# A change to a kernel

A Trainium2 kernel in Tile. Each change is traced through the code before it is run; then its result is given, and at the end why.

## The inputs

From the reference program:

~~~python
kernel_name = 'mk_metaformer_d2_conv_nchw128_0a6681'
~~~

The reference program's inputs, by name, type and shape:

~~~text
x: float32 [2, 128, 64, 64]
L0_conv_b1_offw: float32 [2, 128, 1, 1]
L0_conv_b1_offb: float32 [2]
L0_conv_b1_modw: float32 [1, 128, 1, 1]
L0_conv_b1_modb: float32 [1]
L0_conv_b1_regw: float32 [256, 128, 1, 1]
L0_conv_b1_gng: float32 [256]
L0_conv_b1_gnb: float32 [256]
L0_conv_b2_offw: float32 [2, 128, 1, 1]
L0_conv_b2_offb: float32 [2]
L0_conv_b2_modw: float32 [1, 128, 1, 1]
L0_conv_b2_modb: float32 [1]
L0_conv_b2_regw: float32 [256, 128, 1, 1]
L0_conv_b2_gng: float32 [256]
L0_conv_b2_gnb: float32 [256]
L0_conv_b3_offw: float32 [18, 128, 3, 3]
L0_conv_b3_offb: float32 [18]
L0_conv_b3_modw: float32 [9, 128, 3, 3]
L0_conv_b3_modb: float32 [9]
L0_conv_b3_regw: float32 [256, 128, 3, 3]
L0_conv_b3_gng: float32 [256]
L0_conv_b3_gnb: float32 [256]
L0_conv_b4_offw: float32 [98, 128, 7, 7]
L0_conv_b4_offb: float32 [98]
L0_conv_b4_modw: float32 [49, 128, 7, 7]
L0_conv_b4_modb: float32 [49]
L0_conv_b4_regw: float32 [256, 128, 7, 7]
L0_conv_b4_gng: float32 [256]
L0_conv_b4_gnb: float32 [256]
L0_conv_pool_w: float32 [256, 128, 1, 1]
L0_conv_pool_gng: float32 [256]
L0_conv_pool_gnb: float32 [256]
L0_conv_fuse_w: float32 [128, 1280, 1, 1]
L0_conv_fuse_gng: float32 [128]
L0_conv_fuse_gnb: float32 [128]
L0_ffn_router_w: float32 [128, 8]
L0_ffn_router_b: float32 [8]
L0_ffn_expert_w: float32 [8, 128, 128]
L0_ffn_expert_b: float32 [8, 128]
L1_conv_in_proj_w: float32 [512, 128]
L1_conv_dwconv_w: float32 [512, 1, 5, 5]
L1_conv_conv1d_w: float32 [256, 1, 4]
L1_conv_conv1d_b: float32 [256]
L1_conv_x_proj_w: float32 [40, 256]
L1_conv_dt_proj_w: float32 [256, 8]
L1_conv_dt_proj_b: float32 [256]
L1_conv_A_log: float32 [256, 16]
L1_conv_D: float32 [256]
L1_conv_out_proj_w: float32 [128, 256]
L1_conv_ca_fc1_w: float32 [16, 256]
L1_conv_ca_fc2_w: float32 [256, 16]
L1_conv_sa_conv_w: float32 [1, 2, 7]
L1_ffn_gate_w: float32 [64, 128]
L1_ffn_gate_b: float32 [64]
L1_ffn_weight1: float32 [64, 129, 512]
L1_ffn_weight2: float32 [64, 513, 128]
~~~

## The kernel

This version passes the check below. Parts that the changes do not touch are left out, as marked.

~~~python
import functools
from collections import deque
from contextlib import ExitStack
from itertools import chain
import concourse.bass as bass
import concourse.tile as tile
from concourse import mybir
from concourse._compat import with_exitstack
F32 = mybir.dt.float32
I32 = mybir.dt.int32
AF = mybir.ActivationFunctionType
ALU = mybir.AluOpType
AX = mybir.AxisListType
# ... lines 14 to 16 left out
P = 128
B = 2
C = 128
H = W = 64
N = H * W
NT = N // P
GT = 4
OT = 2
# ... lines 25 to 27 left out
NG = NT // GT
BRANCH = [(1, 0), (1, 0), (3, 1), (7, 3)]
TAPS = [(j, ky, kx, p) for j, (k, p) in enumerate(BRANCH) for ky in range(k) for kx in range(k)]
NTAP = len(TAPS)
FIRST = [0, 1, 2, 11]
NO = 3 * NTAP
TW = H + 3
E0 = 8
E1 = 64
HID = 512
DS = 16
LC = 512
# ... lines 40 to 46 left out
XR, XC = 14, 35
# ... lines 48 to 55 left out
class Env:
    def __init__(self, tc, ctx, d):
        self.tc, self.nc, self.d = tc, tc.nc, d
        cp = ctx.enter_context(tc.tile_pool(name="const", bufs=1))
        nc = self.nc
        self.ident = cp.tile([P, P], F32, name="ident")
# ... lines 62 to 66 left out
        self.zero = cp.tile([P, 512], F32, name="zero")
# ... lines 68 to 74 left out
def token_norm_gen(env, pool, tag, src, dst, eps):
    nc = env.nc
    st = pool.tile([P, GT, 6], F32, name=tag + "_st", tag=tag + "_st")
# ... lines 78 to 89 left out
    for _ in token_norm_gen(*args):
# ... lines 91 to 94 left out
def group_coefs_gen(env, pool, pp, mv, gamma, beta, gm, k, eps, tag):
# ... lines 96 to 98 left out
    ps = pp.tile([P, 2, k], F32, name=tag + "_ps", tag="m")
    nc.vector.tensor_copy(m, mv[:, :, 0])
    nc.tensor.matmul(ps[:, 0, :], gm, m, start=True, stop=True)
    for _ in range(4):
# ... lines 103 to 108 left out
    for _ in range(4):
# ... lines 110 to 119 left out
        self.todo = deque()
# ... lines 121 to 132 left out
def mixed(gens, n):
    todo, live = deque(gens), deque()
    while todo or live:
        if todo and len(live) < n:
            live.append(todo.popleft())
        gen = live.popleft()
        try:
            weight = next(gen)
            live.append(gen)
            yield weight
        except StopIteration:
            pass
def paced(gens, every, most, units):
    todo, live, last, since = deque(gens), deque(), None, every
    while todo or live:
        if todo and (since >= every or not live) and len(live) < most:
            last, since = todo.popleft(), 0
# ... lines 150 to 159 left out
    for _ in mixed(gens, n):
        pass
class L0Conv:
    def __init__(self, env, ctx):
        tc, nc, d = env.tc, env.nc, env.d
        self.env = env
        pool = lambda name, bufs, **kw: ctx.enter_context(tc.tile_pool(name=name, bufs=bufs, **kw))
        wp = pool("l0w", 1)
        self.dp = pool("l0d", 1, space=DRAM)
# ... lines 169 to 180 left out
    def open_offsets(self, pool):
# ... lines 182 to 187 left out
        self.xd = wp.tile([P, 3, XR, XC], F32, name="xd")
# ... lines 189 to 192 left out
        self.sp = pool("l0n", 1)
        self.op = pool("l0o", 1)
    def load_weights(self):
# ... lines 196 to 204 left out
        for r, at in ((0, 0), (2, 26)):
            src = d["wout"][:, at : at + 14, :].rearrange("p (y x) o -> p y x o", y=2)
# ... lines 207 to 210 left out
        base, row = d["c_base"], OT * 2 * NTAP
        for il in range(4):
            own = self.base[il * 32 : (il + 1) * 32]
            at = base.offset + (il % 2) * 2 * NTAP
            load(own[:, 0:2, :], bass.AP(base.tensor, at, [[0, 32], [W * row, 2], [1, NTAP]]))
            at = base.offset + NTAP
# ... lines 217 to 240 left out
        self.env.nc.sync.dma_start(out=self.regw[c], in_=self.env.d["regw"][:, c * CH : (c + 1) * CH, :])
    def zero_table(self, b):
# ... lines 243 to 245 left out
        for y in (0, TW - 2):
            to = flat[y * P * n : (y + 2) * P * n].rearrange("(t p n) -> p t n", t=2, p=P)
            nc.sync.dma_start(out=to, in_=z[:, :n].unsqueeze(1).to_broadcast([P, 2, n]))
        yield
        to = bass.AP(flat.tensor, flat.offset + (2 * TW - 2) * 4 * C, [[TW * 4 * C, H], [4 * C, 4], [1, 4 * C]])
# ... lines 251 to 258 left out
        yield from mixed([self.norm_group(b, g, self.sp, pp, tag, slack=2) for g in range(NG)], 2)
        yield from self.norm_end(b)
    def norm_group(self, b, g, sp, pp, tag, xc=None, xn=None, slack=0):
        env, nc = self.env, self.env.nc
        tab = self.table[b].rearrange("(y x) e -> y x e", x=TW)
        xp = self.xp[b]
        if xc is None:
            xc = sp.tile([P, 512], F32, name=f"xc{g % 2}")
# ... lines 267 to 274 left out
        for _ in range(2 + slack):
# ... lines 276 to 279 left out
        at = self.padc[g % 2][:, :, 3 : 3 + W]
        nc.scalar.copy(at, pb.rearrange("p j (y x) -> p (j y) x", x=W))
        for dy in range(2):
            for dx in range(2):
                q = 2 * dy + dx
                to = tab[2 - dy : 2 - dy + H, 2 - dx : 2 - dx + W, q * C : (q + 1) * C]
                to = to.rearrange("(t two) x c -> two x t c", two=2)
# ... lines 287 to 291 left out
        for _ in range(2 + slack):
# ... lines 293 to 302 left out
    def offset_stream(self, runs, ahead=None):
        nc = self.env.nc
        arith = iter(())
        todo = deque()
        def piece():
            nonlocal arith
            if todo:
                wait, fs = todo[0]
                if wait:
                    todo[0] = wait - 1, fs
# ... lines 313 to 321 left out
        for b, g, dst in runs:
# ... lines 323 to 359 left out
        for _ in arith:
# ... lines 361 to 364 left out
        self.env.nc.sync.dma_start(out=stage, in_=self.xp[b][:, y0 : y0 + XR, :])
# ... lines 366 to 373 left out
    def down(self):
        nc, xd = self.env.nc, self.xd
# ... lines 376 to 380 left out
    def windows(self, name):
# ... lines 382 to 386 left out
        if a == "o":
            src = view(self.xd, k * XR * XC + XC, [(1, n), (2 * XC, r), (1, 32)])
        else:
            src = view(self.yd0 if a == "d" else self.yd1, k * r * XC, [(1, n), (XC, r), (1, 32)])
        self.env.nc.scalar.copy(t, src)
        return t
    def products(self, po, name, wins):
# ... lines 394 to 397 left out
        def weights(u, v):
            if u in MID and v in MID:
                return self.wc[:, MID.index(u), MID.index(v), :]
            if u in MID:
                return self.wb[:, MID.index(u), NOT_MID.index(v), :]
            return self.wa[:, NOT_MID.index(u), (NOT_MID + MID).index(v), :]
        one = (3, "23")
# ... lines 405 to 407 left out
        todo = []
        for i, (m, n, u, v) in enumerate(taps):
            r = rank(u, v)
            at = 33 if r == 0 else 6 if r == 1 and i else 0
# ... lines 412 to 422 left out
    def combine(self, fill, po, run, g, idx, w4, store):
        nc = self.env.nc
        two = lambda ap: ap.unsqueeze(1).to_broadcast([P, 2, NO])
        add = lambda out, x, y: nc.vector.tensor_tensor(out, x, y, ALU.add)
        one = lambda i: po[:, i, :]
# ... lines 428 to 433 left out
        def first():
            run["to"] = self.op.tile([P, OT, NO], F32, name="to")
# ... lines 436 to 450 left out
    def corners(self, y0, py, raw, idx, w4, store):
        nc, sp = self.env.nc, self.op
        yxm = sp.tile([P, 3, OT, NTAP], F32, name="yxm")
        for i, (k, _) in enumerate(BRANCH):
            o, n = 3 * FIRST[i], k * k
            for s in range(3):
                src = raw[:, :, o + s * n : o + (s + 1) * n]
                dst = yxm[:, s, :, FIRST[i] : FIRST[i] + n]
# ... lines 459 to 467 left out
        pos = yxm[:, 0:2, :, :].rearrange("p s j t -> p (s j t)")
# ... lines 469 to 489 left out
        row = sp.tile([P, n], F32, name="row")
# ... lines 491 to 514 left out
    def run(self, build, after):
        env, tc, nc = self.env, self.env.tc, self.env.nc
        pools = lambda ctx: lambda name, bufs, **kw: ctx.enter_context(tc.tile_pool(name=name, bufs=bufs, **kw))
        with ExitStack() as ctx:
# ... lines 519 to 532 left out
            with (
                tc.tile_pool(name="nrm", bufs=3) as sp,
                tc.tile_pool(name="nrmp", bufs=4, space=PSUM) as pp,
            ):
                xs = []
# ... lines 538 to 546 left out
                own = lambda g: xn[:, g % GT, :].rearrange("p (j c) -> p j c", c=C)
# ... lines 548 to 593 left out
            side = ctx.enter_context(tc.tile_pool(name="l0ps", bufs=2, space=PSUM))
# ... lines 595 to 614 left out
    def sample(self, b, g, idx, w4, conv, rest, pace, after):
        env, nc = self.env, self.env.nc
# ... lines 617 to 632 left out
        for br, (k, _) in enumerate(BRANCH):
            for t in range(FIRST[br], FIRST[br] + k * k):
# ... lines 635 to 651 left out
                st = self.stp.tile([P, 512], F32, name="st", bufs=3)
# ... lines 653 to 663 left out
    def product(self, b, g, br, t, st):
        nc = self.env.nc
        self.made[b] += 1
        first, last = t == FIRST[br], t == FIRST[br] + BRANCH[br][0] ** 2 - 1
        if first:
            self.out = [self.p_o.tile([P, 512], F32, name="out") for _ in range(2)]
        for half in range(2):
# ... lines 671 to 687 left out
    def finish(self, b, cp, fp, sp, pp, cs):
        env, nc, d = self.env, self.env.nc, self.env.d
        stats, xm = self.stats[b], self.xm[b]
        ps = lambda shape, name: pp.tile(shape, F32, name=name, tag="m")
# ... lines 692 to 704 left out
        for half in range(2):
# ... lines 706 to 716 left out
        for half in range(2):
# ... lines 718 to 730 left out
        for _ in range(3):
            yield
        held = deque()
        for g in range(nk):
# ... lines 735 to 752 left out
            held.append(functools.partial(nc.vector.bn_stats, fst[:, g, :], fa[:, :cs]))
        for _ in range(2):
            for _ in range(4):
                yield
            held.popleft()()
# ... lines 758 to 765 left out
    def residual(self, b, g, keep, xc, sp):
        nc, cut = self.env.nc, slice(g * 512, (g + 1) * 512)
        nc.sync.dma_start(out=xc, in_=self.env.d["x"][b, :, cut])
        fa = sp.tile([P, 512], F32, name="fa", tag="t", bufs=4)
        nc.sync.dma_start(out=fa, in_=self.fd[b][:, cut])
        for _ in range(3):
# ... lines 772 to 775 left out
        for py in range(2):
            nat = view(xc, py * W, [(2 * W, 4), (2, 32), (1, 2)])
            nc.vector.tensor_tensor(nat, view(fa, py * 256, [(32, 4), (1, 32), (P, 2)]), nat, ALU.add)
        yield
class L0Ffn:
    def __init__(self, env, dp, wp, gp):
        nc, d = env.nc, env.d
        self.env, self.dp, self.gp, self.used = env, dp, gp, 0
# ... lines 784 to 793 left out
    def take(self):
        while self.used > 1:
# ... lines 796 to 799 left out
    def group(self, b, g, residual, norm, x2, sp, pp):
        env, nc = self.env, self.env.nc
        bank = lambda shape, name: pp.tile(shape, F32, name=name, tag="m")
        row = lambda name: sp.tile([P, GT, C], F32, name=name, tag="t", bufs=4)
        xc = sp.tile([P, 512], F32, name="xc", bufs=4)
        yield from residual(b, g, xc, sp)
        yield from self.take()
        pt = bank([P, GT, P], "pt")
        transpose4(nc, env.ident, pt, [xc[:, j * P : (j + 1) * P] for j in range(GT)])
        yield
        xt = row("xt")
        nc.scalar.copy(xt, pt)
# ... lines 812 to 815 left out
        pb = bank([P, GT, P], "pb")
        transpose4(nc, env.ident, pb, [xt[:, j, :] for j in range(GT)])
        yield
        xnt = sp.tile([P, GT, P], F32, name="xnt")
        nc.scalar.copy(xnt, pb)
# ... lines 821 to 823 left out
        pl = bank([P, GT, E0], "pl")
# ... lines 825 to 829 left out
        nc.vector.tensor_tensor(lg, pl, self.rb.unsqueeze(1).to_broadcast([P, GT, E0]), ALU.add)
        self.give()
        s1 = sp.tile([P, GT], F32, name="s1")
        nc.vector.tensor_reduce(s1, lg, AX.X, ALU.max)
        nc.vector.tensor_tensor(lg, lg, s1.unsqueeze(2).to_broadcast([P, GT, E0]), ALU.subtract)
# ... lines 835 to 837 left out
        nc.vector.tensor_reduce(s1, lg, AX.X, ALU.add)
        nc.vector.reciprocal(s1, s1)
        nc.vector.tensor_tensor(lg, lg, s1.unsqueeze(2).to_broadcast([P, GT, E0]), ALU.mult)
        mine = lg.unsqueeze(3).to_broadcast(big)
        other = lg.unsqueeze(2).to_broadcast(big)
        gt = sp.tile(big, F32, name="gt")
        eq = sp.tile(big, F32, name="eq")
        nc.vector.tensor_tensor(gt, other, mine, ALU.is_gt)
        yield
        nc.vector.tensor_tensor(eq, other, mine, ALU.is_equal)
        nc.vector.tensor_tensor(eq, eq, self.tri.unsqueeze(1).to_broadcast(big), ALU.mult)
        nc.vector.tensor_tensor(gt, gt, eq, ALU.add)
        rank = sp.tile([P, GT, E0], F32, name="rank")
        nc.vector.tensor_reduce(rank, gt, AX.X, ALU.add)
# ... lines 852 to 854 left out
        nc.vector.tensor_reduce(s1, gate, AX.X, ALU.add)
        nc.vector.reciprocal(s1, s1)
        nc.vector.tensor_tensor(gate, gate, s1.unsqueeze(2).to_broadcast([P, GT, E0]), ALU.mult)
        yield
        yield from self.take()
        pg = bank([E0, GT, P], "pg")
        for j in range(GT):
            nc.tensor.transpose(pg[:, j, :], gate[:, j, :], env.ident)
        yield
        gtr = sp.tile([E0, 512], F32, name="gtr")
        nc.scalar.copy(gtr, pg.rearrange("e j t -> e (j t)"))
        self.give()
        gd = self.dp.tile([E0, 512], F32, name=f"gd{b}_{g}", tag=f"gd{b}_{g}")
        nc.scalar.dma_start(out=gd, in_=gtr)
        for _ in range(2):
# ... lines 870 to 872 left out
        for _ in range(3):
# ... lines 874 to 881 left out
        for e in range(0, h if not self.gp else 0, 2):
            two = flat.unsqueeze(1).to_broadcast([P, 2, 512])
            nc.vector.tensor_tensor(gb[:, e : e + 2, :], gb[:, e : e + 2, :], two, ALU.mult)
            yield
        yield from self.take()
        po = bank([P, 512], "po")
# ... lines 888 to 894 left out
        nc.vector.tensor_tensor(xc, xc, po, ALU.add)
# ... lines 896 to 898 left out
        pq = bank([P, GT, P], "pq")
        transpose4(nc, env.ident, pq, [xc[:, j * P : (j + 1) * P] for j in range(GT)])
        yield
        xo = row("xo")
        nc.scalar.copy(xo, pq)
        self.give()
        nc.sync.dma_start(out=x2[:, g * GT : (g + 1) * GT, :], in_=xo)
        yield
        yield from norm(b, xo, row("hn"), g, sp, bank, self)
PH, PW = 8, 6
KP = (PH + 4) * (PW + 4)
# ... lines 910 to 947 stand in the diff
        def load(name, shape, src=None):
            t = wp.tile(shape, F32, name="w_" + name)
            nc.sync.dma_start(out=t, in_=d[name] if src is None else src)
            return t
        self.c1w = load("conv1d_w", [P, 2, 4])
        self.c1b = load("conv1d_b", [P, 2])
        self.xpw = load("x_proj_w", [P, 2, 40])
        self.dtb = load("dt_proj_b", [P, 2])
        self.A = load("A_log", [P, 2, DS])
        self.D = load("D", [P, 2])
        self.fc1 = load("ca_fc1_w", [P, 2, 16])
        self.fc2 = load("ca_fc2_w", [16, 256])
        self.saw = load("sa_conv_w", [14, 1])
        yield
        self.sqb = wp.tile([P, len(SQUARES)], F32, name="sqb")
        for i, (_, t, _) in enumerate(SQUARES):
# ... lines 964 to 977 stand in the diff
            yield
    def borders(self, b, hp):
        hs = self.hs[b] = hp.tile([P, NJ, H + 4, PW + 4], F32, name="hs")
        for j in range(NJ):
            self.env.nc.vector.memset(hs[:, j, :, :], 0.0)
            if j % 4 == 3:
                yield
        yield
    def convs(self, b, sp, pp):
        env, nc, d = self.env, self.env.nc, self.env.d
        bank = lambda shape, name: pp.tile(shape, F32, name=name, tag="m")
        held = deque()
        def later(*todo):
            held.append(todo)
            if len(held) > 2:
                for f in held.popleft():
                    f()
        def last():
            while held:
                for f in held.popleft():
                    f()
# ... lines 999 to 1064 stand in the diff
        yield from banks.take()
        pb = bank([P, GT, P], "pb")
        transpose4(nc, env.ident, pb, [hn[:, j, :] for j in range(GT)])
        yield
        pb = pb.rearrange("p j (y x) -> p (j y) x", x=W)
        rows = slice(2 + 8 * g, 10 + 8 * g)
        nc.scalar.copy(
            hs[:, 1:NJ, rows, 0:PW].rearrange("p j y x -> p y j x"),
            pb[:, :, 4:W].rearrange("p y (j x) -> p y j x", x=PW),
        )
        nc.scalar.copy(hs[:, 0, rows, 2:PW], pb[:, :, 0:4])
        banks.give()
        nc.scalar.copy(hs[:, 0 : NJ - 1, rows, PW : PW + 4], hs[:, 1:NJ, rows, 0:4])
        yield
# ... lines 1079 to 1094 stand in the diff
            nc.vector.tensor_reduce(amp[:, half, 0:1], st[:, half, 0, :], AX.X, ALU.add)
            nc.vector.tensor_reduce(amp[:, half, 1:2], st[:, half, 1, :], AX.X, ALU.max)
            nc.vector.tensor_scalar(amp[:, half, 0:1], amp[:, half, 0:1], 1.0 / N, None, ALU.mult)
        yield
        p1 = bank([16, 2], "p1")
        for half in range(2):
            nc.tensor.matmul(p1, self.fc1[:, half, :], amp[:, half, :], start=half == 0, stop=half == 1)
        r1, r2 = one([16, 2], "r1"), one([16, 2], "r2")
        nc.scalar.activation(r1, p1, AF.Sigmoid)
        nc.vector.tensor_tensor(r2, r1, p1, ALU.mult)
        yield
        p2 = bank([P, 2, 2], "p2")
        for half in range(2):
            nc.tensor.matmul(p2[:, half, :], self.fc2[:, half * P : (half + 1) * P], r2, start=True, stop=True)
        ca = one([P, 2], "ca")
        nc.vector.tensor_reduce(ca, p2, AX.X, ALU.add)
# ... lines 1111 to 1117 stand in the diff
            nc.vector.tensor_reduce(zz[:, s, :], zst[:, s, :, :].rearrange("p o s -> p s o"), AX.X, op)
        nc.vector.tensor_scalar(zz[:, 0, :], zz[:, 0, :], 1.0 / 256, None, ALU.mult)
        yield
        att = self.att[b]
        last = W - PW * (NJ - 1)
        for s in range(2):
            img = att[s, 3 : 3 + N].rearrange("(i y x) -> i y x", y=PH, x=W)
            for i in range(NI):
                src = zz[NJ * i : NJ * (i + 1), s, :].rearrange("p (y x) -> p y x", x=PW)
                nc.sync.dma_start(
# ... lines 1128 to 1139 stand in the diff
            nc.sync.dma_start(
                out=sh[7 * s : 7 * s + 7, :],
                in_=bass.AP(att.tensor, att.offset + s * (N + 6) + g * 512, [[1, 7], [1, 512]]),
# ... lines 1143 to 1148 stand in the diff
        nc.scalar.activation(row, pa, AF.Sigmoid)
        nc.sync.dma_start(out=self.sad[b][:, g * 512 : (g + 1) * 512], in_=row)
        yield
    def prepare(self, b, k, sp, pp, res):
# ... lines 1153 to 1170 stand in the diff
        tap = [wk("tap0"), wk("tap1")]
        w1 = lambda half, t: self.w1[b][:, half, t : t + 1]
        for h in halves:
            bias = self.c1b[:, h : h + 1]
            nc.scalar.activation(xs[:, h, :], xc[:, h, 0:LC], AF.Identity, scale=w1(h, 0), bias=bias)
            nc.scalar.mul(tap[h][:, 0, :], xc[:, h, 1 : 1 + LC], w1(h, 1))
            yield
        for t in range(2):
            for h in halves:
                nc.gpsimd.tensor_tensor(xs[:, h, :], xs[:, h, :], tap[h][:, t, :], ALU.add)
                if t == 0:
                    nc.scalar.mul(tap[h][:, 1, :], xc[:, h, 2 : 2 + LC], w1(h, 2))
                yield
        for h in halves:
            nc.gpsimd.tensor_tensor(zz[:, h, :], zz[:, h, :], sa, ALU.mult)
            yield
            u = xs[:, h, :]
            nc.vector.scalar_tensor_tensor(u, xc[:, h, 3 : 3 + LC], w1(h, 3), u, ALU.mult, ALU.add)
        yield from gap(2)
        s1, s2 = wk("sg1"), wk("sg2")
        nc.scalar.activation(s1, xs, AF.Sigmoid)
        nc.scalar.activation(s2, zz, AF.Sigmoid)
        yield from gap(2)
        for h in halves:
            nc.gpsimd.tensor_tensor(xs[:, h, :], xs[:, h, :], s1[:, h, :], ALU.mult)
            yield
        yield
        px = bank([40, LC], "px")
# ... lines 1199 to 1205 stand in the diff
            nc.sync.dma_start(out=bc[:, s, :], in_=xd[8 + s * DS : 8 + (s + 1) * DS, :])
        res.update(bc=bc)
        yield
        v = wk("v")
        pd = []
        for h in halves:
            pd.append(bank([P, LC], "pd"))
            nc.tensor.matmul(pd[h], self.dtw[:, h * P : (h + 1) * P], xd[0:8, :], start=True, stop=True)
            nc.gpsimd.tensor_tensor(zz[:, h, :], zz[:, h, :], s2[:, h, :], ALU.mult)
            yield
        for h in halves:
            nc.scalar.activation(v[:, h, :], pd[h], AF.Identity, bias=self.dtb[:, h : h + 1])
            yield
        e, q = wk("e"), wk("q")
        nc.scalar.activation(e, v, AF.Abs)
        nc.scalar.activation(e, e, AF.Exp, scale=-1.0)
        yield from gap(3)
# ... lines 1223 to 1242 stand in the diff
        res.update(xs=xs, zz=zz, dl=dl, du=du)
    def scan(self, sp, ps, pp, rest, ahead):
        env, nc = self.env, self.env.nc
        states = [sp.tile([P, 2, DS], F32, name=f"state{b}", bufs=1) for b in range(B)]
        for state in states:
            nc.vector.memset(state, 0.0)
        dg = sp.tile([P, 2, P], F32, name="dg", bufs=1)
        for h in range(2):
            nc.vector.tensor_scalar(dg[:, h, :], env.ident, self.D[:, h : h + 1], None, ALU.mult)
        NK = N // LC
# ... lines 1253 to 1256 left out
        for _ in gen:
# ... lines 1258 to 1260 left out
        def drive(u):
            if u < len(units):
                k, n, half = units[u]
                dbs[u] = sp.tile([P, LC], F32, name="db", bufs=AHEAD + 1)
                nc.gpsimd.tensor_tensor(dbs[u], pieces[k]["du"][:, half, :], bcb[u // 2][:, 0, :], ALU.mult)
        def decay(u):
            if u < len(units):
                k, n, half = units[u]
                das[u] = ps.tile([P, LC], F32, name="da", bufs=3)
                dl = pieces[k]["dl"][:, half, :]
                nc.scalar.activation(das[u], dl, AF.Exp, scale=self.A[:, half, n : n + 1])
        def fetch(i):
            for i in range(len(bcb), i + 1):
# ... lines 1274 to 1276 left out
                bcb[i] = sp.tile([P, 2, LC], F32, name="bcb", bufs=BCB)
                nc.sync.dma_start(out=bcb[i], in_=pieces[k]["bc"][n].partition_broadcast(P))
        adds, py = deque(), {}
        def add(k, half, by, what, first, last):
            if first:
                py[k, half] = ps.tile([P, LC], F32, name=f"py{half}", tag=f"py{half}", bufs=1)
            nc.tensor.matmul(py[k, half], by, what, start=first, stop=last)
        def project(k):
            return self.project(k // NK, k % NK, [py.pop((k, h)) for h in range(2)], pieces[k]["zz"], sp, pp)
# ... lines 1286 to 1291 left out
        for u, (k, n, half) in enumerate(units):
            now, i, state = pieces[k], u // 2, states[k // NK]
            if k and n == 1 and half == 0:
                side.todo.appendleft(project(k - 1))
            last = n == DS - 2 and half == 0
            if last and k == NK - 1:
                rest.drain()
            if k + 1 < B * NK and k + 1 not in pieces and (k != NK - 1 or not rest.todo):
# ... lines 1300 to 1305 left out
            s = das.pop(u)
            nc.vector.tensor_tensor_scan(s, s, dbs.pop(u), state[:, half, n : n + 1], ALU.mult, ALU.add)
            if last:
# ... lines 1309 to 1311 left out
            if keep:
                nc.scalar.copy(*keep)
            decay(u + 2)
            sc = sp.tile([P, LC], F32, name="sc", bufs=6)
            nc.vector.tensor_tensor(sc, s, bc[:, 1, :], ALU.mult)
            keep = state[:, half, n : n + 1], s[:, LC - 1 : LC]
            if n == 0 and half == 0:
                adds.extend((u + 3, k, h, dg[:, h, :], now["xs"][:, h, :], True, False) for h in range(2))
            adds.append((u + 2, k, half, env.ident, sc, False, n == DS - 1))
            while adds and adds[0][0] <= u:
                add(*adds.popleft()[1:])
            for _ in range(2 if rest.todo or k != NK - 1 else 4):
                side.step()
            credit += 1
            while credit > 0 and rest.todo:
                credit -= rest.step()
        while adds:
            add(*adds.popleft()[1:])
        for _ in project(B * NK - 1):
            pass
    def project(self, b, k, py, ys, sp, pp):
# ... lines 1333 to 1335 left out
        for half in range(2):
            y = ys[:, half, :]
            nc.vector.tensor_tensor(y, y, py[half], ALU.mult)
# ... lines 1339 to 1356 left out
    def run(self, after, ahead):
        tc = self.env.tc
        with (
            tc.tile_pool(name="scs", bufs=2) as sp,
            tc.tile_pool(name="scp", bufs=2, space=PSUM) as ps,
            tc.tile_pool(name="scm", bufs=3, space=PSUM) as pp,
        ):
# ... lines 1364 to 1369 left out
            self.scan(sp, ps, pp, rest, ahead)
EC = 4
EQ = 16
NHC = HID // P
EARLY = 9
LATE = 4
class L1Ffn:
    def __init__(self, env, ctx):
        self.env, self.ctx = env, ctx
        self.early, self.w1 = None, []
    def fetch(self, pool):
        c = len(self.w1)
        w1 = pool.tile([P, EC, HID], F32, name="wt")
        src = self.env.d["weight1"][c * EC : (c + 1) * EC, 0:C, :].rearrange("e p h -> p e h")
        self.env.nc.sync.dma_start(out=w1, in_=src)
        self.w1.append(w1)
# ... lines 1386 to 1390 left out
    def run(self, x3, out):
        tc, nc, d = self.env.tc, self.env.nc, self.env.d
        env = self.env
        with ExitStack() as ctx:
            wp = ctx.enter_context(tc.tile_pool(name="f1w", bufs=1))
            late = ctx.enter_context(tc.tile_pool(name="f1y", bufs=LATE))
            G = wp.tile([P, N], F32, name="G")
# ... lines 1398 to 1404 left out
            hp = ctx.enter_context(tc.tile_pool(name="f1h", bufs=1))
# ... lines 1406 to 1415 left out
            with (
                tc.tile_pool(name="f1o", bufs=3) as sp,
                tc.tile_pool(name="f1op", bufs=4, space=PSUM) as pp,
# ... lines 1419 to 1432 left out
    def gate(self, x3, G, s1, pd, late):
        env, tc, nc, d = self.env, self.env.tc, self.env.nc, self.env.d
        with (
            tc.tile_pool(name="f1r", bufs=1) as rp,
            tc.tile_pool(name="f1s", bufs=2) as sp,
            tc.tile_pool(name="f1p", bufs=2, space=PSUM) as pp,
        ):
# ... lines 1440 to 1457 left out
            for g in range(NG):
                pl = pp.tile([P, 512], F32, name="pl")
                for b in range(B):
                    dst = xn[:, g * GT : (g + 1) * GT, b, :]
# ... lines 1462 to 1500 left out
            for b in range(B):
                own = slice(b * E1, (b + 1) * E1)
                nc.vector.tensor_copy(rows[own, :], pw[own, b, :])
            nc.tensor.transpose(pd, rows, env.ident)
    def experts(self, hp, pd, ob, w2b, late, then):
        env, tc, nc, d = self.env, self.env.tc, self.env.nc, self.env.d
        K = E1 // EQ
        R = P // EQ
        own = hp.tile([P, E1, P], F32, name="own")
# ... lines 1510 to 1519 left out
        for q in range(K):
            for c in range(NHC):
                to = view(pick, (q * NHC + c) * P + q * EQ, [(E1, B), (1, EQ)])
                nc.gpsimd.tensor_copy(to, view(env.ident, c * B, [(1, B), (R, EQ)]))
        for q in range(K):
            for b in range(B):
                to = view(own, q * EQ * P + b, [(P + R, EQ)])
                nc.vector.tensor_copy(to, pd[:, b * E1 + q * EQ : b * E1 + (q + 1) * EQ])
        with (
            tc.tile_pool(name="f1b", bufs=2) as bp,
            tc.tile_pool(name="f1hp", bufs=2, space=PSUM) as pp,
            tc.tile_pool(name="f1op1", bufs=1, space=PSUM) as po,
        ):
            w2 = {}
            def load(c):
                pool = self.early if c < EARLY else late
                w2[c] = pool.tile([P, EC, NHC, C], F32, name="wt")
                src = d["weight2"][c * EC : (c + 1) * EC, 0:HID, :].rearrange("e (p h) o -> p e h o", h=NHC)
# ... lines 1538 to 1540 left out
            for q in range(K):
# ... lines 1542 to 1547 left out
                hs = bp.tile([P, HID], F32, name="hs")
# ... lines 1549 to 1553 left out
                to = view(own, q * EQ * P, [(P + R, EQ), (B, NHC), (1, B)])
# ... lines 1555 to 1581 left out
def metaformer_kernel(ctx: ExitStack, tc: tile.TileContext, d: dict, out: bass.AP):
    env = Env(tc, ctx, d)
    dp = ctx.enter_context(tc.tile_pool(name="x", bufs=1, space=DRAM))
# ... lines 1585 to 1587 left out
    last = L1Ffn(env, ctx)
    with tc.manual_schedule(engines={ET.PE, ET.DVE, ET.Activation, ET.Pool, ET.SP}), ExitStack() as l0:
        mixer = L1Conv(env, dp, keep, x2, x3)
        def after(b, pp):
            first = b == 0
            with tc.tile_pool(name=f"hp{b}", bufs=1) as hp:
                with tc.tile_pool(name=f"fin{b}", bufs=1) as sp:
# ... lines 1595 to 1597 left out
                with tc.tile_pool(name=f"f0w{b}", bufs=1) as wp, tc.tile_pool(name=f"f0s{b}", bufs=2) as sp:
# ... lines 1599 to 1601 left out
                with tc.tile_pool(name=f"cv{b}", bufs=2) as sp:
# ... lines 1603 to 1607 left out
def _layout(i):
# ... lines 1609 to 1612 left out
    for j, (k, _) in enumerate(BRANCH):
# ... lines 1614 to 1625 left out
    halves = lambda v: v.reshape(2, P).T
# ... lines 1627 to 1655 left out
    part = np.arange(P)
    d["c_ident"] = np.eye(P, dtype=np.float32)
    for n in (16, 8):
        same = part[:, None] // n == part[None, :] // n
        d[f"c_gm{n}"] = same.astype(np.float32) / n
    base = np.empty((P, OT, 2, NTAP), np.float32)
    for t, (_, ky, kx, pad) in enumerate(TAPS):
# ... lines 1663 to 1683 left out
~~~

## The check

Each version is built for the chip and then run in the instruction-level simulator with its race detector on. The run must end, and the outputs must be finite and agree with the reference within bounds. A version can fail by a data race, a semaphore race, a deadlock, NaN or inf, wrong values, a read of memory that it has not written, or a refusal by the build. The simulator fills memory that was never written with NaN and refuses most reads of bytes that still belong to an earlier tile. Tile gives a tile its slot at its first write; tiles of one tag take their slots in the order in which the code first writes them, while other ready work may be reordered; a deadlock over slots is found when the kernel is built.

## Change 1, to the kernel above

~~~diff
--- before.py
+++ after.py
@@ -910,38 +910,40 @@
 NI, NJ = H // PH, (W + PW - 1) // PW
 NPATCH = NI * NJ
 NPOS = PH * PW
-CG = 64
+CG = 128
+YG = 64
+TG = 32
+ORDER = [2, 3, 0, 1]
 SMALL = 0.11
-TB = 1
 AHEAD = 3
 BCB = 5
 def view(ap, offset, dims):
     return bass.AP(ap.tensor, ap.offset + offset, [list(ap.ap[0])] + [list(x) for x in dims])
 def position_matrices(env, pos):
     nc, w = env.nc, env.d["dwconv_w"]
-    n = KP * NPOS * CG
+    n = KP * NPOS * TG
     flat = pos.rearrange("o p s c -> o p (s c)")
-    for o in range(512 // CG):
-        for at in range(0, NPOS * CG, 512):
+    for o in range(512 // TG):
+        for at in range(0, NPOS * TG, 512):
             nc.sync.dma_start(out=flat[o, :, at : at + 512], in_=env.zero[:KP, :512])
-            if at % 1024:
-                yield
+        yield
     for t in range(25):
         dy, dx = divmod(t, 5)
-        for o in range(512 // CG):
+        for o in range(512 // TG):
             to = bass.AP(
                 pos.tensor,
-                pos.offset + o * n + (dy * (PW + 4) + dx) * NPOS * CG,
-                [[((PW + 4) * NPOS + PW) * CG, PH], [(NPOS + 1) * CG, PW], [1, CG]],
+                pos.offset + o * n + (dy * (PW + 4) + dx) * NPOS * TG,
+                [[((PW + 4) * NPOS + PW) * TG, PH], [(NPOS + 1) * TG, PW], [1, TG]],
             )
-            src = w[t : t + 1, o * CG : (o + 1) * CG].unsqueeze(1).to_broadcast([1, PW, CG])
-            nc.sync.dma_start(out=to, in_=src.to_broadcast([PH, PW, CG]))
-            yield
+            src = w[t : t + 1, o * TG : (o + 1) * TG].unsqueeze(1).to_broadcast([1, PW, TG])
+            nc.sync.dma_start(out=to, in_=src.to_broadcast([PH, PW, TG]))
+            if o % 2:
+                yield
 class L1Conv:
     def __init__(self, env, dp, wp, x2, x3):
         nc, d = env.nc, env.d
         self.env, self.dp, self.x2, self.x3 = env, dp, x2, x3
-        self.pos = dp.tile([512 // CG, KP, NPOS, CG], F32, name="pos")
+        self.pos = dp.tile([512 // TG, KP, NPOS, TG], F32, name="pos")
         self.wp, self.hs = wp, {}
     def constants(self):
         nc, d, wp = self.env.nc, self.env.d, self.wp
@@ -964,14 +966,12 @@
             nc.vector.memset(self.sqb[:, i : i + 1], t)
         nc.scalar.activation(self.A, self.A, AF.Exp)
         nc.vector.tensor_scalar(self.A, self.A, -1.0, None, ALU.mult)
-        self.xsd = [self.dp.tile([256, 3 + N], F32, name=f"xsd{b}", tag=f"xsd{b}") for b in range(B)]
+        self.xsd = [self.dp.tile([256, N], F32, name=f"xsd{b}", tag=f"xsd{b}") for b in range(B)]
         self.zsd = [self.dp.tile([256, N], F32, name=f"zsd{b}", tag=f"zsd{b}") for b in range(B)]
         self.att = [self.dp.tile([2, N + 6], F32, name=f"att{b}", tag=f"att{b}") for b in range(B)]
         self.sad = [self.dp.tile([1, N], F32, name=f"sad{b}", tag=f"sad{b}") for b in range(B)]
         self.w1 = [wp.tile([P, 2, 4], F32, name=f"w1_{b}") for b in range(B)]
         for b in range(B):
-            for h in range(2):
-                nc.sync.dma_start(out=self.xsd[b][h * P : (h + 1) * P, 0:3], in_=self.env.zero[:, 0:3])
             for s in range(2):
                 nc.sync.dma_start(out=self.att[b][s : s + 1, 0:3], in_=self.env.zero[0:1, 0:3])
                 nc.sync.dma_start(out=self.att[b][s : s + 1, N + 3 :], in_=self.env.zero[0:1, 0:3])
@@ -999,66 +999,104 @@
                 yield 0.3
             yield
         copy = lambda out, in_: functools.partial(nc.scalar.copy, out, in_)
-        ipw = sp.tile([P, 512], F32, name="ipw", bufs=1)
-        nc.sync.dma_start(out=ipw, in_=d["in_proj_w"])
-        hs = self.hs[b]
-        yield
-        yg = CG if b == 0 else 2 * CG
-        zst = sp.tile([NPATCH, 2, 256 // yg, NPOS], F32, name="zst", bufs=1)
-        for o in range(512 // CG):
-            ch = o * CG % yg
-            if ch == 0:
-                Y = sp.tile([NPATCH, NPOS, yg], F32, name="Y", bufs=1)
-            tm = sp.tile([KP, NPOS, CG], F32, name="tm", bufs=TB)
-            nc.sync.dma_start(out=tm, in_=self.pos[o])
+        hs, own, tm, beside = self.hs[b], {}, {}, deque()
+        def room():
+            while len(held) > 1:
+                for f in held.popleft():
+                    f()
+        halves = [o * CG // TG + q for o in ORDER for q in range(CG // TG)]
+        def weights(i):
+            if i < len(ORDER):
+                o = ORDER[i]
+                own[o] = sp.tile([P, CG], F32, name="ipw", bufs=1)
+                nc.sync.dma_start(out=own[o], in_=d["in_proj_w"][:, o * CG : (o + 1) * CG])
+        def matrices():
+            if halves:
+                q = halves.pop(0)
+                tm[q] = sp.tile([KP, NPOS, TG], F32, name="tm", bufs=2)
+                nc.sync.dma_start(out=tm[q], in_=self.pos[q])
+        def other():
+            for _ in range(2):
+                if beside:
+                    try:
+                        yield next(beside[0])
+                    except StopIteration:
+                        beside.popleft()
+        weights(0)
+        for _ in range(2):
+            matrices()
+        yield 0.5
+        zst = sp.tile([NPATCH, 2, 256 // YG, NPOS], F32, name="zst", bufs=1)
+        st = sp.tile([P, 2, 2, NG], F32, name="st8", bufs=1)
+        for at, o in enumerate(ORDER):
             X = sp.tile([KP, CG, NPATCH], F32, name="X", bufs=1)
-            own = ipw[:, o * CG : (o + 1) * CG]
-            for p0 in range(0, NPATCH, 8):
-                ps = bank([KP, 8, CG], "ps1")
-                for k in range(8):
+            for p0 in range(0, NPATCH, 4):
+                ps = bank([KP, 4, CG], "ps1")
+                for k in range(4):
                     i, j = divmod(p0 + k, NJ)
                     patch = hs[:, j, PH * i : PH * i + PH + 4, :].rearrange("p y x -> p (y x)")
-                    nc.tensor.matmul(ps[:, k, :], patch, own, start=True, stop=True)
-                later(copy(X[:, :, p0 : p0 + 8], ps.rearrange("p k c -> p c k")))
-                yield 0.65
+                    nc.tensor.matmul(ps[:, k, :], patch, own[o], start=True, stop=True)
+                later(copy(X[:, :, p0 : p0 + 4], ps.rearrange("p k c -> p c k")))
+                yield 0.45
+                yield from other()
             yield from last()
-            for c0 in range(0, CG, 8):
-                ps = bank([NPATCH, 8, NPOS], "ps2")
-                for c in range(8):
-                    nc.tensor.matmul(
-                        ps[:, c, :], X[:, c0 + c, :], tm[:, :, c0 + c], start=True, stop=True
-                    )
-                later(copy(Y[:, :, ch + c0 : ch + c0 + 8], ps.rearrange("p c s -> p s c")))
-                yield 0.45
-            yield from last()
-            if ch + CG < yg:
-                continue
-            x_half = o < 4
-            for py in range(PH):
-                img = sp.tile([yg, NI, W], F32, name="img", tag="io", bufs=3)
-                at = (o + 1) * CG % 256 or 256
-                ch = slice(at - yg, at)
-                dst = self.xsd[b][ch, 3:] if x_half else self.zsd[b][ch, :]
-                dst = dst.rearrange("c (i y x) -> c y i x", y=PH, x=W)[:, py, :, :]
-                for x0, nx in ((0, 4), (4, 2)):
-                    ps = bank([yg, nx, NPATCH], "ps3")
-                    for x in range(nx):
-                        nc.tensor.transpose(ps[:, x, :], Y[:, py * PW + x0 + x, :], env.ident[:NPATCH, :NPATCH])
-                    nj = NJ if x0 + nx <= W - PW * (NJ - 1) else NJ - 1
-                    to = view(img, x0, [(W, NI), (PW, nj), (1, nx)])
-                    todo = [copy(to, ps.rearrange("p x (i j) -> p i j x", j=NJ)[:, :, 0:nj, :])]
-                    if x0:
-                        todo.append(functools.partial(nc.sync.dma_start, out=dst, in_=img))
-                    later(*todo)
-                    if x0 or b == B - 1:
+            for part in range(CG // YG):
+                Y = sp.tile([NPATCH, NPOS // 2, 2, YG], F32, name="Y", bufs=1)
+                YS = Y.rearrange("p s h c -> p h s c")
+                ch = part * YG
+                for c0 in range(0, YG, 8):
+                    ps = bank([NPATCH, 8, NPOS], "ps2")
+                    t = tm[(o * CG + ch + c0) // TG]
+                    for c in range(8):
+                        nc.tensor.matmul(
+                            ps[:, c, :], X[:, ch + c0 + c, :], t[:, :, c0 % TG + c], start=True, stop=True
+                        )
+                    later(copy(YS[:, :, :, c0 : c0 + 8], ps.rearrange("p c (h s) -> p h s c", h=2)))
+                    if c0 == 48:
+                        matrices()
+                    yield 0.45
+                    yield from other()
+                yield from last()
+                while beside:
+                    yield from other()
+                x_half = o < 2
+                lo = (o * CG + ch) % 256
+                dst = self.xsd[b] if x_half else self.zsd[b]
+                dst = dst[lo : lo + YG, :].rearrange("c (i y x) -> c y i x", y=PH, x=W)
+                for py in range(PH // 2):
+                    img = sp.tile([P, NI, W], F32, name="img", tag="io", bufs=3)
+                    for x0, nx in ((0, 4), (4, 2)):
+                        ps = bank([P, nx, NPATCH], "ps3")
+                        for x in range(nx):
+                            two = Y[:, py * PW + x0 + x, :, :].rearrange("p h c -> p (h c)")
+                            nc.tensor.transpose(ps[:, x, :], two, env.ident[:NPATCH, :NPATCH])
+                        nj = NJ if x0 + nx <= W - PW * (NJ - 1) else NJ - 1
+                        to = view(img, x0, [(W, NI), (PW, nj), (1, nx)])
+                        todo = [copy(to, ps.rearrange("p x (i j) -> p i j x", j=NJ)[:, :, 0:nj, :])]
+                        if x0:
+                            for h in range(2):
+                                row = dst[:, py + h * PH // 2, :, :]
+                                todo.append(functools.partial(nc.sync.dma_start, out=row, in_=img[h * YG : (h + 1) * YG]))
+                        later(*todo)
                         yield 0.45
-            yield from last()
-            if not x_half:
-                nc.vector.tensor_reduce(zst[:, 0, (o - 4) * CG // yg, :], Y, AX.X, ALU.add)
+                    if py == 1:
+                        matrices()
+                        if part == 0:
+                            weights(at + 1)
+                yield from last()
+                if not x_half:
+                    n = lo // YG
+                    zs = zst[:, :, n, :].rearrange("p k (h s) -> p k s h", h=2)
+                    nc.vector.tensor_reduce(zs[:, 0, :, :], Y, AX.X, ALU.add)
+                    yield
+                    nc.vector.tensor_reduce(zs[:, 1, :, :], Y, AX.X, ALU.max)
                 yield
-                nc.vector.tensor_reduce(zst[:, 1, (o - 4) * CG // yg, :], Y, AX.X, ALU.max)
-            yield
-        yield from mixed([self.position_attention(b, zst, sp, bank), self.channel_attention(b, sp, bank)], 2)
+            if at == 1:
+                beside.append(self.position_attention(b, zst, sp, bank, room))
+            if at == 2:
+                beside.append(mixed([self.channel_stats(b, 0, g, st, sp) for g in range(NG)], 2))
+        yield from mixed([self.channel_stats(b, 1, g, st, sp) for g in range(NG)], 3)
+        yield from self.channel_attention(b, st, sp, bank)
     def norm(self, b, x, hn, g, sp, bank, banks):
         env, nc, hs = self.env, self.env.nc, self.hs[b]
         yield from token_norm_gen(env, sp, "n2", x, hn, 1e-6)
@@ -1079,16 +1117,14 @@
     def channel_stats(self, b, half, g, st, sp):
         nc = self.env.nc
         xs = sp.tile([P, 512], F32, name="xst", tag="io", bufs=3)
-        nc.sync.dma_start(out=xs, in_=self.xsd[b][half * P : (half + 1) * P, 3 + g * 512 : 3 + (g + 1) * 512])
+        nc.sync.dma_start(out=xs, in_=self.xsd[b][half * P : (half + 1) * P, g * 512 : (g + 1) * 512])
         for _ in range(3):
             yield
         nc.vector.tensor_reduce(st[:, half, 0, g : g + 1], xs, AX.X, ALU.add)
         nc.vector.tensor_reduce(st[:, half, 1, g : g + 1], xs, AX.X, ALU.max)
         yield
-    def channel_attention(self, b, sp, bank):
+    def channel_attention(self, b, st, sp, bank):
         nc = self.env.nc
-        st = sp.tile([P, 2, 2, NG], F32, name="st8", bufs=1)
-        yield from mixed([self.channel_stats(b, h, g, st, sp) for h in range(2) for g in range(NG)], 2)
         one = lambda shape, name: sp.tile(shape, F32, name=name, bufs=1)
         amp = one([P, 2, 2], "amp")
         for half in range(2):
@@ -1111,7 +1147,7 @@
         nc.scalar.activation(ca, ca, AF.Sigmoid)
         nc.vector.tensor_tensor(self.w1[b], self.c1w, ca.unsqueeze(2).to_broadcast([P, 2, 4]), ALU.mult)
         yield
-    def position_attention(self, b, zst, sp, bank):
+    def position_attention(self, b, zst, sp, bank, room):
         nc = self.env.nc
         zz = sp.tile([NPATCH, 2, NPOS], F32, name="zz", bufs=1)
         for s, op in enumerate((ALU.add, ALU.max)):
@@ -1128,12 +1164,11 @@
                     out=img[i, :, 0 : W - last].rearrange("y (j x) -> j y x", x=PW), in_=src[0 : NJ - 1, :, :]
                 )
                 nc.sync.dma_start(out=img[i, :, W - last :].unsqueeze(0), in_=src[NJ - 1 : NJ, :, 0:last])
-                if i % 2:
-                    yield
+                yield
         for _ in range(6):
             yield 0.25
-        yield from mixed([self.position_weights(b, g, sp, bank) for g in range(NG)], 3)
-    def position_weights(self, b, g, sp, bank):
+        yield from mixed([self.position_weights(b, g, sp, bank, room) for g in range(NG)], 3)
+    def position_weights(self, b, g, sp, bank, room):
         nc, att = self.env.nc, self.att[b]
         sh = sp.tile([14, 512], F32, name="sh14", tag="io", bufs=3)
         for s in range(2):
@@ -1143,6 +1178,7 @@
             )
         yield
         yield
+        room()
         pa = bank([1, 512], "pa")
         nc.tensor.matmul(pa, self.saw, sh, start=True, stop=True)
         row = sp.tile([1, 512], F32, name="row", tag="io", bufs=3)
@@ -1153,18 +1189,21 @@
         env, nc = self.env, self.env.nc
         l0 = k * LC
         bank = lambda shape, name: pp.tile(shape, F32, name=name, tag="m")
-        wk = lambda name: sp.tile([P, 2, LC], F32, name=name, tag="wk", bufs=5)
+        wk = lambda name: sp.tile([P, 2, LC], F32, name=name, tag="wk", bufs=3)
         xc = sp.tile([P, 2, LC + 3], F32, name="xc", bufs=1)
-        nc.sync.dma_start(
-            out=xc, in_=self.xsd[b].rearrange("(h p) l -> p h l", p=P)[:, :, l0 : l0 + LC + 3]
-        )
+        xsd = self.xsd[b].rearrange("(h p) l -> p h l", p=P)
+        if k:
+            nc.sync.dma_start(out=xc, in_=xsd[:, :, l0 - 3 : l0 + LC])
+        else:
+            nc.gpsimd.memset(xc[:, :, 0:3], 0.0)
+            nc.sync.dma_start(out=xc[:, :, 3:], in_=xsd[:, :, 0:LC])
         def gap(n):
             for _ in range(n):
                 yield
         yield from gap(6)
         zz = sp.tile([P, 2, LC], F32, name="zc")
         nc.sync.dma_start(out=zz, in_=self.zsd[b].rearrange("(h p) l -> p h l", p=P)[:, :, l0 : l0 + LC])
-        sa = sp.tile([P, LC], F32, name="sab", bufs=1)
+        sa = sp.tile([P, LC], F32, name="sab", tag="one", bufs=1)
         nc.sync.dma_start(out=sa, in_=self.sad[b][0, l0 : l0 + LC].partition_broadcast(P))
         halves = range(2)
         xs = sp.tile([P, 2, LC], F32, name="xs", bufs=1)
@@ -1199,7 +1238,7 @@
         for h in halves:
             nc.tensor.matmul(px, self.xpw[:, h, :], xs[:, h, :], start=h == 0, stop=h == 1)
         yield from gap(2)
-        xd = sp.tile([40, LC], F32, name="xd", bufs=1)
+        xd = sp.tile([40, LC], F32, name="xd", tag="one", bufs=1)
         nc.scalar.copy(xd, px)
         bc = self.dp.tile([DS, 2, LC], F32, name=f"bc{b}_{k}", tag=f"bc{b}_{k}")
         for s in range(2):
@@ -1223,20 +1262,19 @@
         nc.vector.tensor_scalar(q, e, LINEAR[0], LINEAR[1], ALU.mult, ALU.add)
         yield
         nc.vector.tensor_tensor(q, q, e, ALU.mult)
-        ts = []
+        dl = sp.tile([P, 2, LC], F32, name="delta")
+        du = sp.tile([P, 2, LC], F32, name="du")
+        ts = [dl, du] * 2
         for i, (sc, _, add) in enumerate(SQUARES):
-            ts.append(wk("t"))
             nc.scalar.activation(ts[i], e, AF.Square, bias=self.sqb[:, i : i + 1], scale=sc)
             yield
             if i:
                 nc.vector.scalar_tensor_tensor(q, ts[i - 1], SQUARES[i - 1][2], q, ALU.add, ALU.mult)
         yield
         nc.vector.scalar_tensor_tensor(q, ts[-1], SQUARES[-1][2], q, ALU.add, ALU.mult)
-        dl = sp.tile([P, 2, LC], F32, name="delta")
         yield
         nc.vector.scalar_tensor_tensor(dl, v, 0.0, q, ALU.max, ALU.add)
         yield from gap(2)
-        du = sp.tile([P, 2, LC], F32, name="du")
         for h in halves:
             nc.gpsimd.tensor_tensor(du[:, h, :], dl[:, h, :], xs[:, h, :], ALU.mult)
             yield
~~~

### Trace

1. Inventory in diff order.
 - Constants: CG 64→128, new YG=64, TG=32, ORDER; TB dropped.
 - `position_matrices` and `self.pos`: blocks of 32 channels.
 - `xsd`: three padding columns and their zero DMAs removed.
 - `convs`: tiles `ipw`, `tm` (2 slots), `X`, `Y`, `img`, `zst`, `st8`; banks ps1, ps2, ps3; helper generators and `room`.
 - `channel_stats`, `channel_attention`: offset 3 removed, `st` passed in.
 - `position_attention`, `position_weights`: `room` passed in and called before `pa`.
 - `prepare`: `wk` 5→3 slots, conditional `xc` load, shared tag "one", `ts` built from `dl` and `du`.

2. `pos`. KP = 12·10 = 120, NPOS = 48. A block is [120,48,32], a row 1536 elements, so `at` is 0, 512, 1024, each 512 wide from `zero[:120]`. There are 16 blocks and n = 120·48·32. Input cell (y+dy)·10 + x+dx feeds output 6y+x. The y step (10·48+6)·32 and the x step 49·32 match. o=0 writes channels 0–31, o=15 writes 480–511. Zero fill precedes taps through the same tile. This closes.

3. Do `tm` keys match the fetches? ORDER gives 8..15, then 0..7. For o=2, part 0, `(o*CG + ch + c0)//TG` is 8 for c0 0–24 and 9 for 32–56. At c0=48 `matrices()` fetches 10 into block 8's slot, whose last matmuls came at c0=24. At py=1 block 11 takes block 9's slot after c0=56. Part 1 reads 10 and 11. The last block, 7, is fetched during o=1's part 0, and later calls find an empty list. `t[:, :, c0 % TG + c]` is the local channel. Two slots suffice.

4. `ipw` has one slot. `weights(at + 1)` runs in part 0 at py=1; all 88 first-stage matmuls with the old columns were issued before that. The last call has i=4 and does nothing. This closes.

5. Banks. ps1 is 4·128·4 = 2048 bytes, exactly one bank; 88/4 = 22 trips, the last ending at patch 87. ps2 is 8·48·4 = 1536 bytes; ps3 is at most 4·88·4 = 1408. Each matmul is its own start/stop group on its own columns; the Trainium skill's PSUM page says a new first matmul clears the bank's written bits and not its data, so neighbours survive.

6. Does `held` starve the tag "m"? At most two copies stay deferred, so a new ps makes three live tiles before `later` issues the oldest copy; "scm" has 3. `room()` cuts the list to one before `pa`, whose sigmoid is issued in the same resume. Early popping only issues copies whose matmuls are already traced. No wait circle follows.

7. `Y` layout [88,24,2,64]: element (s,h,c) is position 24h+s. The copy's PSUM view `p h s c` has shape [88,2,24,8], equal to the YS slice. A transpose reads 128 contiguous elements and gives partitions 64h+c. For py=0 the halves are image rows 0 and 4; for py=3, rows 3 and 7. x0=0 uses 11 columns of patches, since 4 ≤ 64−60; x0=4 uses 10. Thus columns 0–63 of `img` are all written before its DMAs. `lo` is 0, 64, 128, 192 in each 256-channel half. All output rows are covered.

8. `zst`: output zs[:,k] is [88,24,2], and reducing Y over c has the same shape. n is 0,1 for o=2 and 2,3 for o=3. `position_attention` is appended at at=1, after both, so no slice is unwritten. `channel_stats` for half 0 is appended at at=2, after o=0's stores were flushed by `last()`; half 1 follows o=1. Every `st` column is written before `channel_attention`.

9. Tag "io", 3 slots. `while beside` drains side work before any `img`. Inside it `sh` and `row` tiles together may fill all slots; a `row` can then take the slot freed by the `pa` matmul just issued. Each row's DMA frees its slot in turn. Final `channel_stats` keeps three `xst` live, which fits.

10. `wk` with 3 slots. First writes run tap0, tap1, sg1, sg2, v, e, q. sg2 needs tap0, read by the Pool additions already issued; v needs tap1; e needs sg1, consumed by xs·s1; q needs sg2, read in the loop with `pd`. Every release precedes its successor. Tag "one": `sa` is last read by zz·sa, before xd.

11. `ts = [dl, du] * 2`. With four entries, t2 overwrites dl after q consumed t0, and t3 overwrites du after t1. `ts[-1]` is du, which is t3. Final `dl` follows the read of t2, and `du` follows the last q update. With three entries `ts[-1]` would be stale; the length of SQUARES is left out, and a list of exactly four fits this use.

12. `xc`. For k=7 the load covers 3581..4095, 515 columns. For k=0 a legal Pool memset fills 0:3 and the DMA 3:515. Both batches restart at k=0, so the causal padding stays zero.

13. Space. Batch 0's conv tiles go from 2048+1536+12288+12288+22528 = 50688 bytes to 512+1536+12288+12288+45056 = 71680. Batch 1's old sum was 62208, so it gains 9472, while `wk` loses 8192 and the merged tag 2048. If batch 1 runs beside the scan, that balances. Batch 0 gains 20992 bytes with no printed saving, and its neighbouring pools are left out, so the total cannot be formed. The old narrower `yg` for batch 0 hints at a tighter limit there but proves none.

14. Weighing. No certain fault was met. The riskiest new access is the reuse of `dl` and `du` as polynomial temporaries, closed by the `ts[i - 1]` reads preceding each overwrite. The remaining doubts are batch 0's SBUF growth, a build refusal if it overflows, and the unseen SQUARES length. The forecast is a pass.

Verdict before the run: it passes the check (chance of passing: 69 in 100).

### Result

The version passed the check. It also gave the right result on a Trainium2 chip.

## Why change 1 passed

A near version deadlocked:

~~~text
DeadlockException: Deadlock detected!
Tile pa_28090 (needed by I-28091, InstMatmult from kernel.py::1178) is waiting for a slot of tag 'm' of pool 'l0ps' (bufs=2); all of that tag's slots are held by ps1_28021, ps1_28057.
Tile v_28268 (needed by I-28271, InstDMACopy from kernel.py::609) is waiting for a slot of tag 'v' (without tag= or offset=, a tile's tag is its name) of pool 'l0v' (bufs=6); all of that tag's slots are held by v_28063, v_28098, v_28129, v_28160, v_28195, v_28231.
If the tiles on a line above must be live at the same time, raise bufs= for their tag or give some of them another tag.
  line 1713, in kernel: with _tile.TileContext(nc) as tc:
~~~

From that version to this one:

~~~diff
--- before.py
+++ after.py
@@ -1001,4 +1001,8 @@
         copy = lambda out, in_: functools.partial(nc.scalar.copy, out, in_)
         hs, own, tm, beside = self.hs[b], {}, {}, deque()
+        def room():
+            while len(held) > 1:
+                for f in held.popleft():
+                    f()
         halves = [o * CG // TG + q for o in ORDER for q in range(CG // TG)]
         def weights(i):
@@ -1089,5 +1093,5 @@
                 yield
             if at == 1:
-                beside.append(self.position_attention(b, zst, sp, bank))
+                beside.append(self.position_attention(b, zst, sp, bank, room))
             if at == 2:
                 beside.append(mixed([self.channel_stats(b, 0, g, st, sp) for g in range(NG)], 2))
@@ -1144,5 +1148,5 @@
         nc.vector.tensor_tensor(self.w1[b], self.c1w, ca.unsqueeze(2).to_broadcast([P, 2, 4]), ALU.mult)
         yield
-    def position_attention(self, b, zst, sp, bank):
+    def position_attention(self, b, zst, sp, bank, room):
         nc = self.env.nc
         zz = sp.tile([NPATCH, 2, NPOS], F32, name="zz", bufs=1)
@@ -1164,6 +1168,6 @@
         for _ in range(6):
             yield 0.25
-        yield from mixed([self.position_weights(b, g, sp, bank) for g in range(NG)], 3)
-    def position_weights(self, b, g, sp, bank):
+        yield from mixed([self.position_weights(b, g, sp, bank, room) for g in range(NG)], 3)
+    def position_weights(self, b, g, sp, bank, room):
         nc, att = self.env.nc, self.att[b]
         sh = sp.tile([14, 512], F32, name="sh14", tag="io", bufs=3)
@@ -1175,4 +1179,5 @@
         yield
         yield
+        room()
         pa = bank([1, 512], "pa")
         nc.tensor.matmul(pa, self.saw, sh, start=True, stop=True)
~~~

The change most easily breaks where `position_weights` runs between deferred copies. `later` leaves up to two copies unissued, each still holding its `ps1` bank. After `ps1` alone this is harmless: a third `ps1` matmul waits on PE for the oldest copy, and `later` issues that copy to ScalarE directly afterwards.

`pa` differs. `nc.scalar.activation(row, pa, AF.Sigmoid)` is issued in the same resume as its matmul. Without `room()` it stands on ScalarE ahead of both deferred copies.

The near version's message shows the first part: `pa_28090` waits for tag 'm' of 'l0ps' (bufs=2), held by `ps1_28021` and `ps1_28057`. The code supplies the rest. The sigmoid waits for `pa`, `pa` for a slot, the slot for a copy, and the copy stands behind the sigmoid. The stalled `v_28268` is likely a consequence.

`room()` with `while len(held) > 1` issues the older copy ahead of the sigmoid. One `ps1` and `pa` then fit two slots. The deciding rule comes from the message and the code, whose `tc.manual_schedule` keeps ScalarE's instructions in the order written. `channel_attention` needs no such call, since `yield from last()` has emptied `held` by then.

The trace in hindsight. Step 6 decided it, by naming `room()` and the sigmoid in the same resume, but it did not follow the ScalarE order that makes the circle. Its capacity argument, "a new ps makes three live tiles" and '"scm" has 3', is false where the message reports the deadlock: the pool there is 'l0ps' with bufs=2, so the third tile waits for the oldest copy and at most two are live.

Steps 11 and 13 rested on left-out lines: the length of SQUARES, and the pools beside batch 0. The pass settles that the 20992 added bytes fit and that the reuse of `dl` and `du` gives right values.

To carry over. When, in a kernel whose ScalarE order is fixed by `tc.manual_schedule`, a generator that takes a PSUM slot and reads it at once on ScalarE is interleaved with code that defers ScalarE copies, count the slots held by unissued copies for each pool that the code is run with, and where they fill the pool, check that one of them is freed by a copy placed ahead of the new ScalarE read.
